# A change to a kernel

A Trainium2 kernel in raw Bass. Each change is traced through the code before it is run; then its result is given, and at the end why.

## The inputs

From the reference program:

~~~python
kernel_name = 'mk_flamingo_gated_d2_seqx_r8_148d83'
~~~

The reference program's inputs, by name, type and shape:

~~~text
x: float32 [8, 128, 512]
ctx_4096: float32 [8, 128, 512]
pos_BxS2: int32 [8, 128]
mask_BxSxS2_ik0: int32 [8, 128, 128]
g_xattn: float32 [2]
g_ffn: float32 [2]
L0_xattn_Wq: float32 [512, 4096]
L0_xattn_Wk: float32 [512, 1024]
L0_xattn_Wv: float32 [512, 1024]
L0_xattn_Wo: float32 [4096, 512]
L0_ffn_W_q: int32 [512, 512]
L0_ffn_scales: float32 [512, 8]
L0_ffn_zeros: float32 [512, 8]
L0_ffn_mask: int32 [512, 512]
L0_ffn_scale2: float32 [512, 1]
L0_ffn_bias: float32 [512]
L1_xattn_Wq: float32 [512, 512]
L1_xattn_bq: float32 [512]
L1_xattn_Wk: float32 [512, 512]
L1_xattn_bk: float32 [512]
L1_ffn_gate_w: float32 [32, 512]
L1_ffn_expert_w: float32 [32, 512, 512]
L1_ffn_expert_b: float32 [32, 512]
~~~

## The kernel

This version passes the check below. Parts that the changes do not touch are left out, as marked.

~~~python
import concourse.bass as bass
from concourse import mybir
from contextlib import ExitStack
F32 = mybir.dt.float32
F32R = mybir.dt.float32r
I32 = mybir.dt.int32
U32 = mybir.dt.uint32
I8 = mybir.dt.int8
ALU = mybir.AluOpType
ACT = mybir.ActivationFunctionType
AX = mybir.AxisListType
P = 128
NB = 8
S = 128
T = NB * S
E = 512
KC = E // P
# ... lines 18 to 20 left out
NX = 32
# ... lines 22 to 26 left out
def wait(engine, semaphore, g, per, count):
    assert per + count > 0
    value = g * per + count
    if not (isinstance(g, int) and value <= 0):
        engine.wait_ge(semaphore, value)
def program(nc, a, out):
    root = ExitStack()
    with root:
        def sb(name, shape, dt=F32, ctx=root):
            return ctx.enter_context(nc.sbuf_tensor(name, shape, dt))
        def sem(name):
            return root.enter_context(nc.semaphore(name))
        x = sb("x", [P, NB, E])
        xT_hi = sb("xT_hi", [P, KC, T], F32R)
        xT_lo = sb("xT_lo", [P, KC, T], F32R)
        cT_hi = sb("cT_hi", [P, KC, T], F32R)
        cT_lo = sb("cT_lo", [P, KC, T], F32R)
# ... lines 44 to 49 left out
        psum = [root.enter_context(nc.psum_tensor(f"bank{i}", [P, 512], F32)) for i in range(8)]
        TILES = range(NB)
# ... lines 52 to 91 left out
        def product(out_, hi, lo, r_hi, r_lo, start, stop):
            nc.tensor.matmul(out_, hi, r_hi, start=start, stop=False)
            nc.tensor.matmul(out_, hi, r_lo, start=False, stop=False)
            return nc.tensor.matmul(out_, lo, r_hi, start=False, stop=stop)
# ... lines 96 to 125 left out
        def keys_values_upper(act, g):
            wait(act, kv_in, g, 32, 32)
            nc.scalar.activation(wk_hi[:, :, :], raw_k[:, :, :], ACT.Copy).then_inc(wkv_hi_s, 1)
            nc.scalar.activation(wv_hi[:, :, :], raw_v[:, :, :], ACT.Copy).then_inc(wkv_hi_s, 1)
        PAIR = 2 * S
        FIRST_ON_PE = (0, 1)
        proj_mm = sem("proj_mm")
# ... lines 133 to 139 left out
        with ExitStack() as ctx:
# ... lines 141 to 149 left out
            in_small, in_pos, in_mask = (sem(f"in_{n}") for n in ("small", "pos", "mask"))
            in_x, in_ctx = ([sem(f"in_{n}{half}") for half in range(2)] for n in ("x", "ctx"))
            in_rot = sem("in_rot")
            pos_step, rot_turned, ctx_hi = (sem(n) for n in ("pos_step", "rot_turned", "ctx_hi"))
            with nc.Block() as block:
# ... lines 155 to 172 left out
                def _(pool):
# ... lines 174 to 176 left out
                    for t in TILES:
                        pool.indirect_dma_start(
                            out=rotary[:, t, :], out_offset=None, in_=a["rotary"],
                            in_offset=bass.IndirectOffsetOnAxis(ap=pos_row[:, t:t + 1], axis=0)).then_inc(in_rot, 16)
# ... lines 181 to 188 left out
                def _(act):
# ... lines 190 to 205 left out
                    for c in range(KC):
                        act.wait_ge(in_ctx[c // 2], 16)
                        nc.scalar.activation(cT_hi[:, c, :], ctx_raw[:, c, :], ACT.Copy).then_inc(ctx_hi, 1)
# ... lines 209 to 211 left out
                def _(dve):
                    dve.wait_ge(in_pos, 16)
                    nc.vector.tensor_scalar(pos_neg[:, :], pos_raw[:, :], 0.0, float(MAX_POS), ALU.is_lt, ALU.mult).then_inc(pos_step, 1)
                    dve.wait_ge(pos_step, 1)
                    nc.vector.tensor_tensor(pos_wrapped[:, :], pos_raw[:, :], pos_neg[:, :], ALU.add).then_inc(pos_step, 1)
                    dve.wait_ge(pos_step, 2)
                    nc.vector.tensor_scalar(pos_row[:, :], pos_wrapped[:, :], 0.0, float(MAX_POS - 1), ALU.max, ALU.min).then_inc(pos_step, 1)
# ... lines 219 to 238 left out
                def _(pe):
# ... lines 240 to 250 left out
                    for item in FIRST_ON_PE:
                        pe.wait_ge(wq_lo_s, item + 1)
                        project_queries(item % 2, psum[item], slice(0, PAIR)).then_inc(proj_mm, 1)
        with phaseA as ctx:
# ... lines 255 to 266 left out
            gatepost = sb("gatepost", [P, 1], ctx=ctx)
# ... lines 268 to 272 left out
            wo_hi_s, wo_lo_s = sem("wo_hi_done"), sem("wo_lo_done")
            rope_mul, rope_add, rope_sum = (sem(n) for n in ("rope_mul", "rope_add", "rope_sum"))
            v_mm, v_kept, v_turned, v_hi_s, v_lo_s = (sem(n) for n in ("v_mm", "v_kept", "v_turned", "v_hi_done", "v_lo_done"))
            score_mm, score_kept, score_max, exp_done, inv_done, probs_done = (
                sem(n) for n in ("score_mm", "score_kept", "score_max", "exp_done", "inv_done", "probs_done"))
            pT_mm, pT_hi_s, pT_lo_s = sem("pT_mm"), sem("pT_hi_done"), sem("pT_lo_done")
            o_mm, o_hi_s, o_lo_s = sem("o_mm"), sem("o_hi_done"), sem("o_lo_done")
            y_mm, y_added = sem("y_mm"), sem("y_added")
# ... lines 281 to 307 left out
            with nc.Block() as block:
                @block.sync
                def _(sp):
                    def load_out(g):
                        sp.wait_ge(wq_lo_s, 2 * g + 2)
                        sp.dma_start(raw_big[:, :], a["wo"][bass.ds(g, 1)].rearrange("o p n -> p (o n)")).then_inc(big_in, 16)
                    with sp.Fori(1, KVH) as g:
                        sp.wait_ge(wkv_lo_s, 2 * g)
                        sp.dma_start(raw_k[:, :, :], a["wk"][bass.ds(g, 1)].rearrange("o p c n -> p (o c) n")).then_inc(kv_in, 16)
                        sp.dma_start(raw_v[:, :, :], a["wv"][bass.ds(g, 1)].rearrange("o p c n -> p (o c) n")).then_inc(kv_in, 16)
                        sp.wait_ge(wo_lo_s, GR * g)
                        sp.dma_start(raw_big[:, :], a["wq"][bass.ds(g, 1)].rearrange("o p n -> p (o n)")).then_inc(big_in, 16)
                        load_out(g)
                @block.gpsimd
                def _(pool):
                    def out_weights(g):
                        for h in range(GR):
                            wait(pool, wo_hi_s, g, GR, h + 1)
                            nc.gpsimd.tensor_tensor(wo_lo[:, h, :], raw_big[:, h * E:(h + 1) * E],
                                                    wo_hi[:, h, :].bitcast(F32), ALU.subtract).then_inc(wo_lo_s, 1)
                    def item_sum(g, item):
# ... lines 329 to 331 left out
                        if key:
                            nc.gpsimd.tensor_tensor(straight[:, k, :], straight[:, k, :], turned[:, k, :], ALU.add).then_inc(rope_add, 1)
                            wait(pool, rope_add, g, 2, item % ITEMS - 1 + (2 if item >= ITEMS else 0))
                            nc.gpsimd.tensor_tensor(dst, straight[:, k, :], key_scale[:, :].broadcast_to([P, 512]), ALU.mult).then_inc(rope_sum, 1)
                        else:
                            nc.gpsimd.tensor_tensor(dst, shaped(straight[:, k, :], key), shaped(turned[:, k, :], key), ALU.add).then_inc(rope_sum, 1)
# ... lines 338 to 365 left out
                def _(act):
                    def out_weights(g):
                        wait(act, big_in, g, 32, 32)
                        wait(act, y_mm, g, UNITS, 0)
                        for h in range(GR):
                            nc.scalar.activation(wo_hi[:, h, :], raw_big[:, h * E:(h + 1) * E], ACT.Copy).then_inc(wo_hi_s, 1)
# ... lines 372 to 378 left out
                    def probs_upper(g, u):
                        wait(act, pT_mm, g, UNITS, u + 1)
                        wait(act, o_mm, g, UNITS, u - 1)
                        nc.scalar.activation(pT_hi[:, u % 2, :], bank_pT[:, :], ACT.Copy).then_inc(pT_hi_s, 1)
                    def out_upper(g, u):
                        wait(act, o_mm, g, UNITS, u + 1)
                        wait(act, y_mm, g, UNITS, u - 1)
                        nc.scalar.activation(oT_hi[:, u % 2, :, :], bank_o[:, :].rearrange("p (h t) -> p h t", h=GR), ACT.Copy).then_inc(o_hi_s, 1)
                    def keep_values(g, half):
                        wait(act, v_mm, g, 2, half + 1)
                        nc.scalar.activation(vT[:, half * HALF:(half + 1) * HALF], bank_v[:, :], ACT.Copy).then_inc(v_kept, 1)
                    def values_upper(g):
                        for half in range(2):
                            wait(act, v_turned, g, 2, half + 1)
                            nc.scalar.activation(v_hi[:, 4 * half:4 * half + 4, :], bank_v[:, :].rearrange("p (b d) -> p b d", b=4),
                                                 ACT.Copy).then_inc(v_hi_s, 1)
# ... lines 395 to 423 left out
                def _(dve):
                    def item_products(g, item):
# ... lines 426 to 432 left out
                        for src, dst in ((slice(0, 64), slice(64, 128)), (slice(64, 128), slice(0, 64))):
                            last = nc.vector.tensor_tensor(shaped(turned[dst, k, :], key), shaped(bank[src, :], key),
                                                           spread_over(sinT[src, tok], key), ALU.mult)
                        last.then_inc(rope_mul, 1)
                    def keep_scores(g, u):
# ... lines 438 to 444 left out
                        nc.vector.tensor_reduce(negmax[:, u, :], filled[:, u, :, :], AX.X, ALU.max, negate=True).then_inc(score_max, 1)
# ... lines 446 to 448 left out
                    def probs_rest(g, u):
                        wait(dve, pT_hi_s, g, UNITS, u + 1)
                        nc.vector.tensor_tensor(pT_lo[:, u % 2, :], bank_pT[:, :], pT_hi[:, u % 2, :].bitcast(F32), ALU.subtract).then_inc(pT_lo_s, 1)
                    def out_rest(g, u):
                        wait(dve, o_hi_s, g, UNITS, u + 1)
                        nc.vector.tensor_tensor(oT_lo[:, u % 2, :, :], bank_o[:, :].rearrange("p (h t) -> p h t", h=GR),
                                                oT_hi[:, u % 2, :, :].bitcast(F32), ALU.subtract).then_inc(o_lo_s, 1)
                    def add_out(g, u):
                        wait(dve, y_mm, g, UNITS, u + 1)
                        nc.vector.scalar_tensor_tensor(x[:, u % UNITS, :], bank_y[:, :], gates[:, 0:1], x[:, u % UNITS, :], ALU.mult, ALU.add).then_inc(y_added, 1)
                    def values_rest(g):
                        for half in range(2):
                            wait(dve, v_hi_s, g, 2, half + 1)
                            rows = slice(4 * half, 4 * half + 4)
                            nc.vector.tensor_tensor(v_lo[:, rows, :], bank_v[:, :].rearrange("p (b d) -> p b d", b=4),
                                                    v_hi[:, rows, :].bitcast(F32), ALU.subtract).then_inc(v_lo_s, 1)
# ... lines 465 to 492 left out
                def _(pe):
# ... lines 494 to 543 left out
                    def attend(g, u):
# ... lines 545 to 548 left out
                        product(bank_o[:, :], v_hi[:, u % UNITS, :], v_lo[:, u % UNITS, :], pT_hi[:, u % 2, :], pT_lo[:, u % 2, :], True, True).then_inc(o_mm, 1)
                    def project_out(g, u):
                        wait(pe, o_lo_s, g, UNITS, u + 1)
                        wait(pe, y_added, g, UNITS, u)
                        for h in range(GR):
                            if u == 0:
                                wait(pe, wo_lo_s, g, GR, h + 1)
                            mm = product(bank_y[:, :], oT_hi[:, u % 2, h, :], oT_lo[:, u % 2, h, :], wo_hi[:, h, :], wo_lo[:, h, :], h == 0, h == GR - 1)
                        mm.then_inc(y_mm, 1)
                    def group(g):
                        for step, u, items, turn, att, out_unit in steps(g):
# ... lines 560 to 575 left out
                            if turn is not None:
                                turn_probs(g, turn)
# ... lines 578 to 581 left out
                    with pe.Fori(1, KVH - 1) as g:
                        group(g)
                    group(KVH - 1)
                    group(KVH)
        words = sb("words", [P, 2, KC, E], I32)
        last_xn = words[:, :, :, :].bitcast(F32).rearrange("p a c n -> p (a c) n")
        logitsT = sb("logitsT", [NX, T])
        logits = sb("logits", [P, NB, NX])
        best = sb("best", [P, NB, 8])
# ... lines 591 to 597 stand in the diff
        pair_codes = sb("pair_codes", [P, TOP, NB])
        m_in = sem("m_in")
        xn_rows = nc.dram_tensor("xn_rows", [T, E], F32, kind="Internal").ap()
        rows_out = sem("rows_out")
        with ExitStack() as ctx:
            xn = sb("xn1", [P, 2, E], ctx=ctx)
            wint, wmask = words[:, 0, :, :], words[:, 1, :, :]
            scales = sb("scales", [P, KC, NG], ctx=ctx)
            zeros = sb("zeros", [P, KC, NG], ctx=ctx)
            scale2 = sb("scale2", [P, KC], ctx=ctx)
            weight = sb("weight", [P, KC, E], ctx=ctx)
            wT_hi, wT_lo = (sb(f"wT_{n}", [P, KC, E], F32R, ctx) for n in ("hi", "lo"))
            bias = sb("bias", [P, E], ctx=ctx)
            summed = sb("summed", [P, 2, E], ctx=ctx)
            w_hi, w_lo = (sb(f"l1_w_{n}", [P, KC, E], F32R, ctx) for n in ("hi", "lo"))
            b1 = sb("l1_bias", [P, 2, KC], ctx=ctx)
            c_raw = sb("l1_ctx", [P, NB, E], ctx=ctx)
            k1 = sb("l1_k", [P, KC, T], ctx=ctx)
# ... lines 616 to 622 left out
            SC1 = float(E) ** -0.5
            f_words, f_small, f_float, f_deq, f_turned, f_hi, f_lo, f_mm, f_sum, f_added = (
                sem(f"f_{n}") for n in ("words", "small", "float", "deq", "turned", "hi", "lo", "mm", "sum", "added"))
            g_bias, g_ctx, g_gate = (sem(f"g_in_{n}") for n in ("bias", "ctx", "gate"))
            (g_whi, g_wlo, g_mm, g_kept, g_smm, g_max, g_nb, g_exp, g_inv, g_turned, g_pkept, g_omm, g_added) = (
                sem(f"g_{n}") for n in ("whi", "wlo", "mm", "kept", "smm", "max", "nb", "exp", "inv", "turned",
                                        "pkept", "omm", "added"))
            m_ghi, m_glo, m_log, m_logk, m_lturn, m_lkept = (sem(f"m_{n}") for n in ("ghi", "glo", "log", "logk", "lturn", "lkept"))
# ... lines 631 to 636 left out
            with nc.Block() as block:
                @block.sync
                def _(sp):
                    sp.dma_start(words[:, 0, :, :], a["wint"]).then_inc(f_words, 16)
                    for dst, src in ((scales, "scales"), (zeros, "zeros"), (scale2, "scale2")):
                        sp.dma_start(dst[:], a[src]).then_inc(f_small, 16)
# ... lines 643 to 650 left out
                    for k in range(EARLY):
                        sp.dma_start(early_w[:, k, :, :], a["ew"][k]).then_inc(w_in[k], 16)
# ... lines 653 to 659 left out
                def _(pool):
                    def weights_rest(w):
                        for c in range(KC):
                            pool.wait_ge(g_whi, KC * w + c + 1)
                            nc.gpsimd.tensor_tensor(w_lo[:, :, columns(c)], loaded[:, :, columns(c)],
                                                    w_hi[:, :, columns(c)].bitcast(F32), ALU.subtract).then_inc(g_wlo, 1)
# ... lines 666 to 670 left out
                    nc.gpsimd.tensor_tensor(wide, wide,
                                            zeros[:, :, :].rearrange("p c g -> p (c g)").unsqueeze(2).broadcast_to(shape), ALU.subtract).then_inc(f_deq, 1)
# ... lines 673 to 675 left out
                    nc.gpsimd.tensor_tensor(weight[:, :, :], weight[:, :, :], scale2[:, :].unsqueeze(2).broadcast_to([P, KC, E]), ALU.mult).then_inc(f_deq, 1)
# ... lines 677 to 681 left out
                    nc.gpsimd.tensor_tensor(gw_lo[:, :, :], gw[:, :, :], gw_hi[:, :, :].bitcast(F32), ALU.subtract).then_inc(m_glo, 1)
                @block.scalar
                def _(act):
                    def weights_upper(w):
# ... lines 686 to 688 left out
                        for c in range(KC):
                            nc.scalar.activation(w_hi[:, :, columns(c)], loaded[:, :, columns(c)], ACT.Copy).then_inc(g_whi, 1)
                    def keep(i):
                        w, c, half = item(i)
# ... lines 693 to 703 left out
                    def probs_kept(n):
                        act.wait_ge(g_turned, n + 1)
                        nc.scalar.activation(l1pT[:, :], psum[5][:, :], ACT.Copy).then_inc(g_pkept, 1)
                    def logits_kept(n):
                        act.wait_ge(m_log, n + 1)
                        nc.scalar.activation(logitsT[:, half_of(n)], psum[5][0:NX, :], ACT.Copy).then_inc(m_logk, 1)
                        act.wait_ge(m_lturn, n + 1)
                        nc.scalar.activation(logits[:, 4 * n:4 * n + 4, :], psum[2 + n][:, 0:4 * NX].rearrange("p (t e) -> p t e", t=4),
                                             ACT.Copy).then_inc(m_lkept, 1)
# ... lines 713 to 716 left out
                    nc.scalar.activation(weight[:, :, :], wint, ACT.Copy).then_inc(f_float, 1)
# ... lines 718 to 721 left out
                    nc.scalar.activation(loaded[:, :, :], wmask, ACT.Copy).then_inc(f_float, 1)
# ... lines 723 to 728 left out
                    for c in range(KC):
                        act.wait_ge(f_turned, c + 1)
                        nc.scalar.activation(wT_hi[:, c, :], psum[4 + c][:, :], ACT.Copy).then_inc(f_hi, 1)
                    weights_upper(1)
                    act.wait_ge(g_gate, 16)
                    nc.scalar.activation(gw_hi[:, :, :], gw[:, :, :], ACT.Copy).then_inc(m_ghi, 1)
# ... lines 735 to 763 left out
                def _(dve):
# ... lines 765 to 772 left out
                    for c in range(KC):
                        dve.wait_ge(f_hi, c + 1)
                        nc.vector.tensor_tensor(wT_lo[:, c, :], psum[4 + c][:, :], wT_hi[:, c, :].bitcast(F32), ALU.subtract).then_inc(f_lo, 1)
                    def add_forward(t):
                        dve.wait_ge(f_mm, t + 1)
                        nc.vector.tensor_tensor(summed[:, t % 2, :], psum[4 + t % 2][:, :], bias[:, :], ALU.add).then_inc(f_sum, 1)
                        dve.wait_ge(f_sum, t + 1)
                        nc.vector.scalar_tensor_tensor(x[:, t, :], summed[:, t % 2, :], gates[:, 2:3], x[:, t, :], ALU.mult, ALU.add).then_inc(f_added, 1)
# ... lines 781 to 802 left out
                    def softmax_parts(n):
                        dve.wait_ge(g_smm, n + 1)
                        nc.vector.tensor_reduce(l1max[:, :], psum[4][:, :].rearrange("p (b k) -> p b k", b=4), AX.X, ALU.max).then_inc(g_max, 1)
# ... lines 806 to 812 left out
                    def add_attended(n):
                        for b in range(4):
                            dve.wait_ge(g_omm, 4 * n + b + 1)
                            nc.vector.scalar_tensor_tensor(x[:, 4 * n + b, :], psum[6 + b % 2][:, :], l1scale[:, b:b + 1], x[:, 4 * n + b, :],
                                                           ALU.mult, ALU.add).then_inc(g_added, 1)
# ... lines 818 to 844 left out
                def _(pe):
                    def project(i):
                        w, c, half = item(i)
# ... lines 848 to 850 left out
                        if w and c == 0:
                            pe.wait_ge(ln_lo, 2 * NB + 4 * (half + 1))
# ... lines 853 to 948 left out
                    route(0)
                    turn_logits(0)
                    for t in HALVES[1]:
                        norm_turn(pe, 3, t, last_xn)
                    route(1)
                    turn_logits(1)
        EXTRA = (TOP * T - 1) // P
        SLOTS = NX + EXTRA
# ... lines 957 to 968 stand in the diff
            wts = sb("wts", [P, TOP, NB], ctx=ctx)
            onehot = sb("onehot", [P, TOP, NB, NX], ctx=ctx)
            at_place = xT_hi[:, 0:2, :].rearrange("p c (j n) -> p (c j) n", n=P)
            in_slot = xT_lo[:, 0:2, :].rearrange("p c (j n) -> p (c j) n", n=P)[:, :, 0:COLUMNS]
            chosen = xT_hi[:, 2, 0:NB * NX].rearrange("p (t e) -> p t e", e=NX)
            chosen_upto = xT_hi[:, 3, 0:NB * NX].rearrange("p (t e) -> p t e", e=NX)
            before = xT_lo[:, 2, 0:P]
            ones = xT_lo[:, 3, 0:P]
            weighted = sb("weighted", [P, TOP, NB, NX], ctx=ctx)
            combT = logitsT[:, :].rearrange("e (t p) -> e t p", p=P)
            rank = sb("rank", [P, NB + 1, NX], I32, ctx)
            rank_full, rank_rest = (sb(n, [P, NB + 1, NX], I32, ctx) for n in ("rank_full", "rank_rest"))
# ... lines 981 to 983 left out
            over = sb("over", [P, NB, NX], ctx=ctx)
            slot = sb("slot", [P, NB, NX], ctx=ctx)
            comb = over
            place_of_pair, slot_of_pair = (sb(n, [P, TOP, NB], ctx=ctx) for n in ("place_of_pair", "slot_of_pair"))
            passed = sb("passed", [P, 16, NX], ctx=ctx)
            owner = sb("owner", [P, 16], ctx=ctx)
            owner_at = sb("owner_at", [P, 17], I32, ctx)
            place_row = sb("place_row", [P, SLOTS], I32, ctx)
# ... lines 992 to 1032 stand in the diff
                    sp.dma_start(before_raw, a["before"]).then_inc(m_const, 16)
# ... lines 1034 to 1059 stand in the diff
                                     picked.rearrange("(c t p) e -> p c t e", c=TOP, p=P)[:, :, t, :]).then_inc(y_in[t], 16)
                    for first, last in ((0, 3), (3, 6), (6, 8)):
                        sp.wait_ge(y_added2, TOP * last)
                        sp.dma_start(out[:, first:last, :], x[:, first:last, :]).then_inc(m_out, 16)
                    sp.wait_ge(m_out, 16 * 3)
# ... lines 1065 to 1134 stand in the diff
                    nc.vector.tensor_tensor(diff[:, :], best[:, :, 1], best[:, :, 0], ALU.subtract).then_inc(diff_ready, 1)
                    done = [0]
                    def step(op):
                        done[0] += 1
                        op.then_inc(m_step, 1)
                    def ready():
                        dve.wait_ge(m_step, done[0])
                    def over_experts(ap):
                        return ap.unsqueeze(1).broadcast_to([P, NB, NX])
# ... lines 1144 to 1153 left out
                    ready()
# ... lines 1155 to 1157 left out
                    ready()
                    nc.vector.tensor_tensor(chosen, onehot[:, 0, :, :], onehot[:, 1, :, :], ALU.add).then_inc(chosen_ready, 1)
                    step(nc.vector.tensor_tensor(tile_sums[:, 0, 4:, :], onehot[:, 0, :, :], onehot[:, 1, :, :], ALU.add))
                    ready()
                    for n in range(3):
                        src, dst, by = n % 2, (n + 1) % 2, 1 << n
                        total = chosen_upto if n == 2 else tile_sums[:, dst, 4:, :]
                        step(nc.vector.tensor_tensor(total, tile_sums[:, src, 4:, :], tile_sums[:, src, 4 - by:4 + NB - by, :], ALU.add))
                        ready()
                    nc.vector.memset(gatepost[:, 0:1], 0.0).then_inc(chosen_ready, 1)
                    dve.wait_ge(m_rank, 1)
# ... lines 1169 to 1177 left out
                    for n in range(5):
                        src, dst, by = n % 2, (n + 1) % 2, 1 << n
# ... lines 1180 to 1183 left out
                    summed_to = upto[:, 1, 16:]
# ... lines 1185 to 1187 left out
                    ready()
                    step(nc.vector.tensor_tensor(over[:, :, :], full[:, 0:NB, :], over_experts(ahead[:, :]), ALU.add))
                    step(nc.vector.tensor_reduce(place_of_pair[:, :, :], weighted[:, :, :, :], AX.X, ALU.add))
                    ready()
                    nc.vector.tensor_tensor(at_place, number(P), by_pair(place_of_pair[:, :, :], P), ALU.is_equal).then_inc(m_built, 1)
                    step(nc.vector.tensor_tensor(over[:, :, :], over[:, :, :], over_experts(experts), ALU.subtract))
                    ready()
                    step(nc.vector.scalar_tensor_tensor(over[:, :, :], full[:, 0:NB, :], 0.0, over[:, :, :], ALU.is_gt, ALU.mult))
                    ready()
                    step(nc.vector.tensor_tensor(slot[:, :, :], over[:, :, :], over_experts(experts), ALU.add))
                    ready()
                    for k in range(TOP):
                        step(nc.vector.tensor_tensor(weighted[:, k, :, :], onehot[:, k, :, :], slot[:, :, :], ALU.mult))
                    ready()
                    step(nc.vector.tensor_reduce(slot_of_pair[:, :, :], weighted[:, :, :, :], AX.X, ALU.add))
                    ready()
                    step(nc.vector.tensor_tensor(in_slot, number(COLUMNS), by_pair(slot_of_pair[:, :, :], COLUMNS), ALU.is_equal))
                    ready()
                    nc.vector.tensor_tensor(in_slot, in_slot.bitcast(F32), by_pair(pair_codes[:, :, :], COLUMNS), ALU.mult).then_inc(m_built, 1)
                    dve.wait_ge(m_exp, 1)
                    step(nc.vector.tensor_scalar_add(edp1[:, :], ediff[:, :], 1.0))
                    ready()
                    step(nc.vector.reciprocal(wts[:, 0, :], edp1[:, :]))
                    ready()
                    step(nc.vector.tensor_tensor(wts[:, 1, :], wts[:, 0, :], ediff[:, :], ALU.mult))
                    ready()
                    step(nc.vector.tensor_scalar(wts[:, :, :], wts[:, :, :], gates[:, 3:4], None, ALU.mult))
                    ready()
                    for k in range(TOP):
                        step(nc.vector.tensor_tensor(weighted[:, k, :, :], onehot[:, k, :, :], over_tokens(wts[:, k, :]), ALU.mult))
                    ready()
                    nc.vector.tensor_tensor(comb[:, :, :], weighted[:, 0, :, :], weighted[:, 1, :, :], ALU.add).then_inc(comb_ready, 1)
                    dve.wait_ge(m_laid, 1)
                    step(nc.vector.tensor_scalar(nobody[:, :], psum[2][:, 0:SLOTS], 0.0, float(NOWHERE + 1), ALU.is_equal, ALU.mult))
# ... lines 1222 to 1255 stand in the diff
                        for c in range(TOP):
                            if c:
                                dve.wait_ge(y_added2, 2 * t + 1)
                            nc.vector.scalar_tensor_tensor(x[:, t, :], chosen_y[:, c, t, :], wts[:, c, t:t + 1], x[:, t, :],
                                                           ALU.mult, ALU.add).then_inc(y_added2, 1)
                @block.tensor
                def _(pe):
                    pe.wait_ge(exact, 2)
                    pe.wait_ge(chosen_ready, 1)
                    nc.tensor.matmul(psum[3][:, 0:NB * NX], before, chosen.rearrange("p t e -> p (t e)"),
                                     start=True, stop=False, skip_group_check=True)
                    pe.wait_ge(chosen_ready, 2)
                    nc.tensor.matmul(psum[3][:, NX:(NB + 1) * NX], ones, chosen_upto.rearrange("p t e -> p (t e)"),
                                     start=False, stop=True, skip_group_check=True).then_inc(m_rank, 1)
                    pe.wait_ge(m_built, 2)
# ... lines 1271 to 1316 stand in the diff
    import numpy as np
    import concourse.bacc as bacc
    from concourse.bass_utils import run_bass_kernel_spmd
    def chunked(w):
        w = np.asarray(w)
        return w.reshape(-1, P, w.shape[1]).transpose(1, 0, 2)
    inv = (1.0 / np.float32(10000.0) ** (np.arange(0, D, 2, dtype=np.float32) / np.float32(D))).astype(np.float32)
    angle = np.arange(MAX_POS, dtype=np.float32)[:, None] * inv[None, :]
    cos, sin = np.cos(angle), np.sin(angle)
    wq = np.asarray(L0_xattn_Wq).reshape(KC, P, KVH, GR * D)
    wo = np.asarray(L0_xattn_Wo).reshape(KVH, GR, D, E)
    layout = {
        "x": np.asarray(x).transpose(1, 0, 2),
        "ctxT": np.asarray(ctx_4096).reshape(T, KC, P).transpose(2, 1, 0),
        "ctx": np.asarray(ctx_4096).transpose(1, 0, 2),
        "pos": np.asarray(pos_BxS2).T,
# ... lines 1333 to 1335 left out
        "wo": wo.transpose(0, 2, 1, 3).reshape(KVH, P, GR * E),
# ... lines 1337 to 1342 left out
        "scale2": np.asarray(L0_ffn_scale2).reshape(KC, P).T,
        "fbias": np.asarray(L0_ffn_bias),
        "wq1": chunked(np.asarray(L1_xattn_Wq).T),
        "wk1": chunked(np.asarray(L1_xattn_Wk).T),
        "b1": np.stack([np.asarray(L1_xattn_bk).reshape(KC, P).T, np.asarray(L1_xattn_bq).reshape(KC, P).T], axis=1),
        "gw": chunked(np.asarray(L1_ffn_gate_w).T),
        "ew": np.asarray(L1_ffn_expert_w).transpose(0, 2, 1).reshape(NX, KC, P, E).transpose(0, 2, 1, 3),
# ... lines 1350 to 1364 left out
~~~

## The check

Each version is built for the chip and then run in the instruction-level simulator with its race detector on. The run must end, and the outputs must be finite and agree with the reference within bounds. A version can fail by a data race, a semaphore race, a deadlock, NaN or inf, wrong values, a read of memory that it has not written, or a refusal by the build. The simulator fills memory that was never written with NaN and refuses most reads of bytes that still belong to an earlier tile.

## Change 1, to the kernel above

~~~diff
--- before.py
+++ after.py
@@ -591,7 +591,7 @@
         best_at = sb("best_at", [P, NB, 8], U32)
         m_best = sem("m_best")
         EARLY = 2
-        RING = 8
+        RING = 9
         early_w = sb("early_w", [P, EARLY, KC, E])
         w_in = [sem(f"w_in{k}") for k in range(RING)]
         numbers = sb("numbers", [P, P])
@@ -957,12 +957,13 @@
         COLUMNS = SLOTS + SLOTS % 2
         LANES = 4
         ALWAYS = NX + LANES
-        ROUNDS = -(-ALWAYS // RING)
+        TAKEN = 8
         NOWHERE = 4 * T
         picked = nc.dram_tensor("picked", [TOP * T, E], F32, kind="Internal").ap()
         with ExitStack() as ctx:
             late_w = sb("late_w", [P, RING - EARLY, KC, E], ctx=ctx)
             def expert_weights(k):
+                k = k % RING
                 return early_w[:, k, :, :] if k < EARLY else late_w[:, k - EARLY, :, :]
             bestf = sb("bestf", [P, NB, TOP], ctx=ctx)
             diff, ediff, edp1 = (sb(n, [P, NB], ctx=ctx) for n in ("diff", "ediff", "edp1"))
@@ -992,41 +993,38 @@
             place_token = sb("place_token", [P, SLOTS], I32, ctx)
             nobody = sb("nobody", [P, SLOTS], ctx=ctx)
             eb = sb("eb", [NX, E], ctx=ctx)
-            taken = sb("taken", [P, RING, E], ctx=ctx)
-            takenT = sb("takenT", [P, LANES, KC, P], ctx=ctx)
+            taken = sb("taken", [P, TAKEN, E], ctx=ctx)
+            def turned_hi(k):
+                return xT_hi[:, :, (k % TAKEN) * P:(k % TAKEN + 1) * P]
+            def turned_lo(k):
+                return xT_lo[:, :, (k % TAKEN) * P:(k % TAKEN + 1) * P]
+            def expert_hi(k):
+                return cT_hi[:, :, (k % 2) * E:(k % 2 + 1) * E]
+            def expert_lo(k):
+                return cT_lo[:, :, (k % 2) * E:(k % 2 + 1) * E]
             before_raw, ones_raw = taken[:, 4, 0:P], taken[:, 5, 0:P]
             tile_sums = taken[:, 6:8, 0:(4 + NB) * NX].rearrange("p k (t e) -> p k t e", e=NX)
             result = loaded
             chosen_y = late_w[:, 0:4, :, :].rearrange("p k c n -> p (k c) n").rearrange("p (k t) n -> p k t n", k=TOP)
-            take_at = sb("take_at", [P, RING], I32, ctx)
-            give_at = sb("give_at", [P, LANES], I32, ctx)
             gatepost = sb("gatepost3", [P, 2], ctx=ctx)
-            zero = sb("zero", [P, 1], ctx=ctx)
-            m_const, m_step, m_exp, m_rank, m_built, m_laid, m_cT, m_cTk, m_bmm, m_badd, m_out = (
-                sem(f"m_{n}") for n in ("const", "step", "exp", "rank", "built", "laid", "cT", "cTk", "bmm", "badd", "out"))
+            blank, m_const, m_step, m_exp, m_rank, m_built, m_laid, m_cT, m_cTk, m_bmm, m_badd, m_out = (
+                sem(f"m_{n}") for n in ("blank", "const", "step", "exp", "rank", "built", "laid", "cT", "cTk", "bmm", "badd", "out"))
             rows_ready, tokens_ready, owners_ready, constants, chosen_ready, diff_ready, comb_ready = (
                 sem(n) for n in ("rows_ready", "tokens_ready", "owners_ready", "constants", "chosen_ready", "diff_ready", "comb_ready"))
-            t_in = [sem(f"t_in{k}") for k in range(RING)]
+            t_in = [sem(f"t_in{k}") for k in range(TAKEN)]
             y_out = [sem(f"y_out{k}") for k in range(LANES)]
-            take_set, give_set, t_turned, t_kept, e_mm, e_kept = (
-                sem(n) for n in ("take_set", "give_set", "t_turned", "t_kept", "e_mm", "e_kept"))
+            t_turned, t_hi, t_lo, w_hi_s, w_lo_s, e_half, e_mm, e_kept = (
+                sem(n) for n in ("t_turned", "t_hi", "t_lo", "w_hi_done", "w_lo_done", "e_half", "e_mm", "e_kept"))
             y_in = [sem(f"y_in{t}") for t in TILES]
             y_added2 = sem("y_added2")
             exact = sem("exact")
-            def slots(r):
-                return range(ALWAYS - RING * (ROUNDS - 1) if isinstance(r, int) and r == ROUNDS - 1 else RING)
-            REST = [divmod(s, RING) for s in range(ALWAYS, SLOTS)]
+            REST = range(ALWAYS, SLOTS)
+            def after(engine, semaphore, count):
+                if count > 0:
+                    engine.wait_ge(semaphore, count)
             def if_needed(engine):
                 extra_slots = engine.value_load(owner_at[0:1, 16:17], min_val=0, max_val=EXTRA)
                 return engine.If(extra_slots > ALWAYS - NX)
-            def lane_turn(k):
-                return k // LANES
-            def rounds(engine, one):
-                one(0)
-                with engine.Fori(1, ROUNDS - 1) as r:
-                    one(r)
-                one(ROUNDS - 1)
-            LANE_ROUND = 16 * RING // LANES
             with nc.Block() as block:
                 @block.sync
                 def _(sp):
@@ -1034,26 +1032,27 @@
                     sp.dma_start(eb[:, :], a["eb"]).then_inc(m_const, 16)
                     for k in range(EARLY, RING):
                         sp.dma_start(expert_weights(k), a["ew"][k]).then_inc(w_in[k], 16)
-                    def weights(r, k, expert):
-                        wait(sp, e_mm, r, RING, k - RING + 1)
-                        sp.dma_start(expert_weights(k), a["ew"][bass.ds(expert, 1)].rearrange("o p c n -> p (o c) n")).then_inc(w_in[k], 16)
-                    def extra_weights(r, k):
-                        n = r * RING + k - NX
-                        weights(r, k, sp.value_load(owner_at[0:1, n:n + 1], min_val=0, max_val=NX - 1))
+                    def weights(k, expert):
+                        after(sp, w_lo_s, 2 * (k - RING + 1))
+                        if isinstance(expert, int):
+                            src = a["ew"][expert]
+                        else:
+                            src = a["ew"][bass.ds(expert, 1)].rearrange("o p c n -> p (o c) n")
+                        sp.dma_start(expert_weights(k), src).then_inc(w_in[k % RING], 16)
+                    def extra_weights(k):
+                        weights(k, sp.value_load(owner_at[0:1, k - NX:k - NX + 1], min_val=0, max_val=NX - 1))
                     def given(slots):
                         for lane in range(LANES):
                             sp.wait_ge(y_out[lane], 16 * len(range(lane, slots, LANES)))
-                    STATIC = NX // RING
-                    with sp.Fori(1, STATIC) as r:
-                        for k in range(RING):
-                            weights(r, k, r * RING + k)
+                    for k in range(RING, NX):
+                        weights(k, k)
                     sp.wait_ge(owners_ready, 1)
-                    for k in slots(ROUNDS - 1):
-                        extra_weights(ROUNDS - 1, k)
+                    for k in range(NX, ALWAYS):
+                        extra_weights(k)
                     given(ALWAYS)
                     with if_needed(sp):
-                        for r, k in REST:
-                            extra_weights(r, k)
+                        for k in REST:
+                            extra_weights(k)
                         given(SLOTS)
                     for t in TILES:
                         sp.dma_start(chosen_y[:, :, t, :],
@@ -1065,70 +1064,79 @@
                 @block.gpsimd
                 def _(pool):
                     nc.gpsimd.memset(ones_raw, 1.0).then_inc(constants, 1)
-                    nc.gpsimd.memset(zero[:, :], 0.0).then_inc(constants, 1)
-                    pool.wait_ge(constants, 2)
+                    pool.wait_ge(chosen_ready, 2)
+                    nc.gpsimd.memset(taken[:, :, :], 0.0).then_inc(blank, 1)
+                    pool.wait_ge(blank, 1)
                     pool.wait_ge(rows_out, 32)
                     pool.wait_ge(tokens_ready, 1)
-                    def carry(n):
-                        nc.gpsimd.tensor_tensor(gatepost[:, n:n + 1], zero[:, :], zero[:, :], ALU.add)
-                    def take(r, k):
-                        lane = k % RING
-                        wait(pool, t_turned, r, RING, k - RING + 1)
-                        carry(0)
-                        nc.gpsimd.tensor_copy(take_at[:, lane:lane + 1], place_token[:, bass.ds(r * RING + k, 1)]).then_inc(take_set, 1)
-                        wait(pool, take_set, r, RING, k + 1)
-                        carry(1)
+                    def take(k):
+                        lane = k % TAKEN
+                        after(pool, t_turned, k - TAKEN + 1)
                         pool.indirect_dma_start(out=taken[:, lane, :], out_offset=None, in_=xn_rows,
-                                                in_offset=bass.IndirectOffsetOnAxis(ap=take_at[:, lane:lane + 1].bitcast(U32), axis=0)).then_inc(t_in[lane], 16)
-                    def give(r, k):
+                                                in_offset=bass.IndirectOffsetOnAxis(ap=place_token[:, k:k + 1].bitcast(U32), axis=0),
+                                                bounds_check=T - 1, oob_is_err=False).then_inc(t_in[lane], 16)
+                    def give(k):
                         lane = k % LANES
-                        wait(pool, e_kept, r, RING, k + 1)
-                        carry(0)
-                        nc.gpsimd.tensor_copy(give_at[:, lane:lane + 1], place_row[:, bass.ds(r * RING + k, 1)]).then_inc(give_set, 1)
-                        wait(pool, give_set, r, RING, k + 1)
-                        carry(1)
-                        pool.indirect_dma_start(out=picked, out_offset=bass.IndirectOffsetOnAxis(ap=give_at[:, lane:lane + 1].bitcast(U32), axis=0),
+                        pool.wait_ge(e_kept, k + 1)
+                        pool.indirect_dma_start(out=picked, out_offset=bass.IndirectOffsetOnAxis(ap=place_row[:, k:k + 1].bitcast(U32), axis=0),
                                                 in_=result[:, lane, :], in_offset=None, bounds_check=TOP * T - 1, oob_is_err=False).then_inc(y_out[lane], 16)
-                    for k in range(RING):
-                        take(0, k)
-                    def one(r):
-                        for k in slots(r):
-                            if not (isinstance(r, int) and RING * (r + 1) + k >= ALWAYS):
-                                take(r, k + RING)
-                            give(r, k)
-                    one(0)
-                    with pool.Fori(1, ROUNDS - 2) as r:
-                        one(r)
-                    one(ROUNDS - 2)
-                    one(ROUNDS - 1)
+                    for k in range(TAKEN):
+                        take(k)
+                    for k in range(ALWAYS):
+                        if k + TAKEN < ALWAYS:
+                            take(k + TAKEN)
+                        give(k)
                     pool.wait_ge(owners_ready, 1)
                     with if_needed(pool):
-                        for r, k in REST[:RING]:
-                            take(r, k)
-                        for r, k in REST:
-                            if RING * (r + 1) + k < SLOTS:
-                                take(r, k + RING)
-                            give(r, k)
+                        for k in REST[:TAKEN]:
+                            take(k)
+                        for k in REST:
+                            if k + TAKEN < SLOTS:
+                                take(k + TAKEN)
+                            give(k)
                 @block.scalar
                 def _(act):
                     act.wait_ge(m_const, 32)
                     nc.scalar.activation(before, before_raw, ACT.Copy).then_inc(exact, 1)
-                    act.wait_ge(constants, 2)
+                    act.wait_ge(constants, 1)
                     nc.scalar.activation(ones, ones_raw, ACT.Copy).then_inc(exact, 1)
                     act.wait_ge(diff_ready, 1)
                     nc.scalar.activation(ediff[:, :], diff[:, :], ACT.Exp).then_inc(m_exp, 1)
-                    def keep_turned(r, k):
-                        wait(act, t_turned, r, RING, k + 1)
-                        wait(act, e_mm, r, RING, k - LANES + 1)
-                        nc.scalar.activation(takenT[:, k % LANES, :, :], psum[k % 2][:, :].rearrange("p (c t) -> p c t", c=KC), ACT.Copy).then_inc(t_kept, 1)
-                    def one(r):
-                        for k in slots(r):
-                            keep_turned(r, k)
-                    rounds(act, one)
+                    def turned_upper(k):
+                        act.wait_ge(t_turned, k + 1)
+                        after(act, e_mm, k - TAKEN + 1)
+                        nc.scalar.activation(turned_hi(k), psum[k % 2][:, :].rearrange("p (c t) -> p c t", c=KC), ACT.Copy).then_inc(t_hi, 1)
+                    def expert_upper(k, half):
+                        if half == 0:
+                            act.wait_ge(w_in[k % RING], 16 + 16 * (k // RING))
+                            after(act, e_half, k - 1)
+                        else:
+                            after(act, e_mm, k - 1)
+                        rows = slice(2 * half, 2 * half + 2)
+                        nc.scalar.activation(expert_hi(k)[:, rows, :], expert_weights(k)[:, rows, :], ACT.Copy).then_inc(w_hi_s, 1)
+                    def keep_result(k):
+                        lane = k % LANES
+                        act.wait_ge(e_mm, k + 1)
+                        after(act, y_out[lane], 16 * (k // LANES))
+                        nc.scalar.activation(result[:, lane, :], psum[4 + lane][:, :], ACT.Copy).then_inc(e_kept, 1)
+                    def one(k, end):
+                        if k + 1 < end:
+                            expert_upper(k + 1, 0)
+                            turned_upper(k + 1)
+                            expert_upper(k + 1, 1)
+                        keep_result(k)
+                    expert_upper(0, 0)
+                    expert_upper(0, 1)
+                    turned_upper(0)
+                    for k in range(ALWAYS):
+                        one(k, ALWAYS)
                     act.wait_ge(owners_ready, 1)
                     with if_needed(act):
-                        for r, k in REST:
-                            keep_turned(r, k)
+                        expert_upper(ALWAYS, 0)
+                        expert_upper(ALWAYS, 1)
+                        turned_upper(ALWAYS)
+                        for k in REST:
+                            one(k, SLOTS)
                 @block.vector
                 def _(dve):
                     dve.wait_ge(m_best, 2 * NB)
@@ -1222,34 +1230,52 @@
                     ready()
                     nc.vector.scalar_tensor_tensor(place_row[:, :], psum[2][:, 0:SLOTS], -1.0, nobody[:, :], ALU.add, ALU.add).then_inc(rows_ready, 1)
                     dve.wait_ge(rows_ready, 1)
-                    nc.vector.tensor_scalar(place_token[:, :], place_row[:, :], T - 1, None, ALU.bitwise_and).then_inc(tokens_ready, 1)
+                    nc.vector.tensor_scalar(place_token[:, :], place_row[:, :], NOWHERE | (T - 1), None, ALU.bitwise_and).then_inc(tokens_ready, 1)
                     for n in range(2):
                         dve.wait_ge(m_cT, n + 1)
                         nc.vector.tensor_copy(combT[:, 4 * n:4 * n + 4, :], psum[3 + n][0:NX, :].rearrange("p (t q) -> p t q", t=4)).then_inc(m_cTk, 1)
-                    for j in range(16):
-                        last = nc.vector.tensor_scalar(passed[:, j, :], summed_to, float(j), None, ALU.is_le)
-                    step(last)
-                    ready()
-                    step(nc.vector.tensor_reduce(owner[:, :], passed[:, :, :], AX.X, ALU.add))
-                    ready()
-                    nc.vector.tensor_copy(owner_at[:, 16:17], summed_to[:, NX - 1:NX])
-                    nc.vector.tensor_scalar(owner_at[:, 0:16], owner[:, :], float(NX - 1), None, ALU.min).then_inc(owners_ready, 1)
-                    def keep_result(r, k):
-                        lane = k % LANES
-                        wait(dve, e_mm, r, RING, k + 1)
-                        wait(dve, y_out[lane], r, LANE_ROUND, 16 * lane_turn(k))
-                        nc.vector.tensor_copy(result[:, lane, :], psum[4 + lane][:, :]).then_inc(e_kept, 1)
-                    def one(r):
-                        for k in slots(r):
-                            keep_result(r, k)
-                    rounds(dve, one)
-                    for t in TILES:
+                    def turned_rest(k):
+                        dve.wait_ge(t_hi, k + 1)
+                        nc.vector.tensor_tensor(turned_lo(k), psum[k % 2][:, :].rearrange("p (c t) -> p c t", c=KC),
+                                                turned_hi(k).bitcast(F32), ALU.subtract).then_inc(t_lo, 1)
+                    def expert_rest(k, half):
+                        dve.wait_ge(w_hi_s, 2 * k + half + 1)
+                        rows = slice(2 * half, 2 * half + 2)
+                        nc.vector.tensor_tensor(expert_lo(k)[:, rows, :], expert_weights(k)[:, rows, :],
+                                                expert_hi(k)[:, rows, :].bitcast(F32), ALU.subtract).then_inc(w_lo_s, 1)
+                    def add_bias(t):
                         dve.wait_ge(m_bmm, t + 1)
                         nc.vector.tensor_tensor(x[:, t, :], psum[2 + t % 2][:, :], x[:, t, :], ALU.add).then_inc(m_badd, 1)
+                    def owners():
+                        for j in range(16):
+                            last = nc.vector.tensor_scalar(passed[:, j, :], summed_to, float(j), None, ALU.is_le)
+                        step(last)
+                        ready()
+                        step(nc.vector.tensor_reduce(owner[:, :], passed[:, :, :], AX.X, ALU.add))
+                        ready()
+                        nc.vector.tensor_copy(owner_at[:, 16:17], summed_to[:, NX - 1:NX])
+                        nc.vector.tensor_scalar(owner_at[:, 0:16], owner[:, :], float(NX - 1), None, ALU.min).then_inc(owners_ready, 1)
+                    def one(k, end):
+                        if k + 1 < end:
+                            expert_rest(k + 1, 0)
+                            turned_rest(k + 1)
+                            expert_rest(k + 1, 1)
+                    expert_rest(0, 0)
+                    expert_rest(0, 1)
+                    for t in TILES:
+                        add_bias(t)
+                    turned_rest(0)
+                    for k in range(ALWAYS):
+                        one(k, ALWAYS)
+                        if k == 1:
+                            owners()
                     dve.wait_ge(owners_ready, 1)
                     with if_needed(dve):
-                        for r, k in REST:
-                            keep_result(r, k)
+                        expert_rest(ALWAYS, 0)
+                        expert_rest(ALWAYS, 1)
+                        turned_rest(ALWAYS)
+                        for k in REST:
+                            one(k, SLOTS)
                     dve.wait_ge(m_badd, NB)
                     for t in TILES:
                         dve.wait_ge(y_in[t], 16)
@@ -1271,46 +1297,48 @@
                     for j in range(TOP * NB):
                         mm = nc.tensor.matmul(psum[2][:, 0:COLUMNS], at_place[:, j, :], in_slot[:, j, :], start=j == 0, stop=j == TOP * NB - 1)
                     mm.then_inc(m_laid, 1)
-                    def turn(r, k):
-                        lane = k % RING
-                        wait(pe, t_in[lane], r, 16, 16 + 16 * (k // RING))
-                        wait(pe, t_kept, r, RING, k - 1)
+                    def turn(k):
+                        lane = k % TAKEN
+                        pe.wait_ge(t_in[lane], 16 + 16 * (k // TAKEN))
+                        after(pe, t_lo, k - 1)
                         for c in range(KC):
                             mm = nc.tensor.transpose(psum[k % 2][:, c * P:(c + 1) * P], taken[:, lane, c * P:(c + 1) * P], ident[:, :])
                         mm.then_inc(t_turned, 1)
-                    def multiply(r, k):
+                    def multiply(k):
                         lane = k % LANES
-                        wait(pe, t_kept, r, RING, k + 1)
-                        wait(pe, w_in[k], r, 16, 16)
-                        wait(pe, e_kept, r, RING, k - LANES + 1)
+                        pe.wait_ge(t_lo, k + 1)
+                        after(pe, e_kept, k - LANES + 1)
                         for c in range(KC):
-                            mm = nc.tensor.matmul(psum[4 + lane][:, :], takenT[:, lane, c, :], expert_weights(k)[:, c, :], start=c == 0, stop=c == KC - 1)
+                            if c % 2 == 0:
+                                pe.wait_ge(w_lo_s, 2 * k + c // 2 + 1)
+                            mm = product(psum[4 + lane][:, :], turned_hi(k)[:, c, :], turned_lo(k)[:, c, :],
+                                         expert_hi(k)[:, c, :], expert_lo(k)[:, c, :], c == 0, c == KC - 1)
+                            if c == 1:
+                                mm.then_inc(e_half, 1)
                         mm.then_inc(e_mm, 1)
-                    def one(r):
-                        for k in slots(r):
-                            if not (isinstance(r, int) and RING * r + k + 1 == ALWAYS):
-                                turn(r, k + 1)
-                            multiply(r, k)
                     pe.wait_ge(comb_ready, 1)
                     for t in TILES:
                         mm = nc.tensor.transpose(psum[3 + t // 4][0:NX, (t % 4) * P:(t % 4 + 1) * P], comb[:, t, :], ident[:, :])
                         if t % 4 == 3:
                             mm.then_inc(m_cT, 1)
-                    turn(0, 0)
+                    pe.wait_ge(rows_ready, 1)
                     pe.wait_ge(m_cTk, 2)
-                    rounds(pe, one)
-                    pe.wait_ge(rows_ready, 1)
                     for t in TILES:
                         if t >= 2:
                             pe.wait_ge(m_badd, t - 1)
                         nc.tensor.matmul(psum[2 + t % 2][:, :], combT[:, t, :], eb[:, :], start=True, stop=True).then_inc(m_bmm, 1)
+                    turn(0)
+                    for k in range(ALWAYS):
+                        if k + 1 < ALWAYS:
+                            turn(k + 1)
+                        multiply(k)
                     pe.wait_ge(owners_ready, 1)
                     with if_needed(pe):
-                        turn(*REST[0])
-                        for r, k in REST:
-                            if (r, k) != REST[-1]:
-                                turn(r, k + 1)
-                            multiply(r, k)
+                        turn(ALWAYS)
+                        for k in REST:
+                            if k + 1 < SLOTS:
+                                turn(k + 1)
+                            multiply(k)
 def kernel(x, ctx_4096, pos_BxS2, mask_BxSxS2_ik0, g_xattn, g_ffn, L0_xattn_Wq, L0_xattn_Wk, L0_xattn_Wv,
            L0_xattn_Wo, L0_ffn_W_q, L0_ffn_scales, L0_ffn_zeros, L0_ffn_mask, L0_ffn_scale2, L0_ffn_bias,
            L1_xattn_Wq, L1_xattn_bq, L1_xattn_Wk, L1_xattn_bk, L1_ffn_gate_w, L1_ffn_expert_w, L1_ffn_expert_b):
~~~

### Trace

1. Hunks in order.
- H1: `RING` 8→9; nine `w_in`; `late_w` holds 7 slots.
- H2: `TAKEN = 8`; `expert_weights` takes `k % RING`.
- H3: `takenT`, `take_at`, `give_at`, `zero` go; `turned_hi/lo` alias `xT_hi/lo`, `expert_hi/lo` alias `cT_hi/lo`; new semaphores `blank, t_hi, t_lo, w_hi_s, w_lo_s, e_half`; helper `after`.
- H4 (SP): weight loads unrolled, gated by `w_lo_s`.
- H5 (Pool): memset of `taken`; gathers and scatters index `place_token`/`place_row` directly; gather gains a bounds check. ACT: upper halves and `keep_result`.
- H6 (DVE): token mask; lower halves; `add_bias` and `owners` moved.
- H7 (PE): bias matmuls moved before `turn(0)`; `multiply` uses `product`, with an `e_half` increment.

2. Constants. `TOP` is left out; `2 * t + 1` and `weighted[:, 0]`, `[:, 1]` give 2. EXTRA = 2047//128 = 15, SLOTS = 47, COLUMNS = 48, ALWAYS = 36, REST = 36..46, NOWHERE = 4096.

3. Space. `late_w` gains 4×512×4 = 8192 bytes; `takenT` frees 4×4×128×4 = 8192 bytes; `take_at`, `give_at`, `zero` free more. Semaphores: +1 `w_in`, +1 `blank`, +2 in the group of eight. No growth of note in SBUF; the semaphore total cannot be formed.

4. Weight ring. SP overwrites slot k%9 after `w_lo_s >= 2*(k-8)`. k=9: 2, so both `expert_rest(0,·)` are done, and these waited `w_hi_s` 1 and 2, covering ACT's reads. k=31: 46 covers expert 22. k=46: 76 covers expert 37. ACT waits `16 + 16*(k//9)`: k=9 gives 32 on `w_in[0]`; k=36 gives 80, the fifth load (0, 9, 18, 27, 36). One load per semaphore is in flight. DVE's read of the raw weights follows through `w_hi_s`.

5. `expert_hi/lo` slots k%2. Half 0 of expert k waits `e_half >= k-1`: for k=2, multiply(0) chunks 0 and 1 have finished, the only readers of rows 0:2 besides `expert_rest(0,0)`, which those matmuls waited on. Half 1 waits `e_mm >= k-1`. DVE's write of `expert_lo` follows ACT's through `w_hi_s >= 2k+half+1`. `c == 1` and `c == 3` are different matmuls, so each carries one increment; the Trainium skill, "TensorE: Matmul & The Clock Gate", states that matmuls complete in program order. First write, k=0: `cT` was last used in an earlier block.

6. Is `at_place`/`in_slot`/`before`/`ones`/`chosen` still read when `turned_hi(0)` lands in `xT_hi`? Chain: `m_laid` → DVE `place_token` → `tokens_ready` → gather → `t_in` → `turn(0)` → `t_turned`. The `m_rank` matmuls precede `m_laid` on PE. Reuse of slot k%8 waits `e_mm >= k-7`. Both are ordered. The writers are F32R outputs of ACT and DVE, and `product` gets F32R on all four operands.

7. The memset of all of `taken` waits only `chosen_ready >= 2`. Is ACT's read of `before_raw` (row 4) and `ones_raw` (row 5) finished by then?
- ACT: `act.wait_ge(m_const, 32)`, copy `before_raw`, `exact` 1; `act.wait_ge(constants, 1)`, copy `ones_raw`, `exact` 2.
- The only printed waiter on `exact` is PE: `pe.wait_ge(exact, 2)`.
- `chosen_ready` is raised by DVE twice: on `chosen` and on `memset(gatepost[:, 0:1], 0.0)`. The printed DVE waits before these are `m_best` and `m_step`; `dve.wait_ge(m_rank, 1)`, which would carry `exact`, comes after the second increment.
- Lines 1144–1153 and 1155–1157 are left out. They may hold a wait on `m_const`; a wait on `exact` has no printed sign.
- In the old code row 4 was first overwritten by a gather behind `tokens_ready`, which lies behind `exact` through PE. The new memset lies ahead of that chain.
- So on the printed lines nothing orders Pool's write of rows 4 and 5 after ACT's reads, nor after SP's DMA write into `before_raw`. Pool's own `memset(ones_raw)` also loses its `pool.wait_ge(constants, 2)`, leaving two Pool writes to row 5 without a wait.
- `m_best` needs care: it is waited at the start of this block and incremented in a part left out, most likely the previous block, and carries nothing about ACT's copies here. The DMA of `before` has about 2 µs of fixed cost, and DVE's run to `chosen_ready` 2 is roughly a dozen small operations, so real overlap is possible too.
This is an unordered write against read and against a DMA write in SBUF.

8. `tile_sums` (rows 6, 7): the last reader is followed by `ready()` before the gatepost memset, so `chosen_ready` 2 covers it. That wait protects rows 6–7 only.

9. Gather. Empty places get row -1+0+4097 = 4096; mask 4096|1023 keeps 4096, above `T - 1`, skipped with `oob_is_err=False`; the row keeps zeros or an earlier gather, finite. Real rows up to 2047 mask to the token. `give` reads `place_row`, ordered through `tokens_ready`, which follows `rows_ready`. Scatter of empty rows is dropped as before. `take(k+8)` waits `t_turned >= k+1`; PE waits `16+16*(k//8)`, k=36 on lane 4: 80, fifth use.

10. PSUM. `turn(k)` into bank k%2 waits `t_lo >= k-1`; DVE reads after ACT through `t_hi`. Bias matmuls use banks 2, 3 after `rows_ready` and `m_cTk` 2; DVE's `place_row` read of bank 2 is covered. Bank 4 (`combT` second half) is covered by `m_cTk` 2 before multiply(0). `multiply(k)` waits `e_kept >= k-3`. `keep_result` waits `y_out >= 16*(k//4)`: k=4 gives 16, k=46 gives 176.

11. Deadlock. ACT: upper(0,0), (0,1), turned(0) needs `turn(0)`, which follows bias matmul 7, needing `m_badd` 6; DVE does `add_bias` after `expert_rest(0,·)`, available. one(0): upper(1,·), turned(1), keep(0). one(1): upper(2,0) needs `e_half` 1; turned(2) needs turn(2), needing `t_lo` 1; upper(2,1) needs `e_mm` 1; multiply(1) needs `t_lo` 2, `w_lo_s` 4, all issued in one(0). Pool: take(8) needs `t_turned` 1, give(0) `e_kept` 1. `owners()` runs at k=1, before SP needs it at 32. In the branch, turn(36) needs take(36), issued first. No cycle shows.

12. `chosen_y` overwrites `late_w` after `given`, which follows every `e_kept` and so every `w_lo_s`. `owner_at[16]` is written one instruction ahead of the increment, as a whole unchanged group; readers wait `owners_ready`.

13. Weighing. The rings, banks and counts close. The open place is the memset of `taken` against the DMA into `before_raw` and ACT's reads of rows 4 and 5, met at the very start of the last block, before any expert work. The race detector is expected to report it; only a wait in the left-out DVE lines covering `exact` would close it. The forecast is a data race.

Verdict before the run: it fails with a data race (chance of passing: 27 in 100).

### Result

The version failed with a data race.

~~~text
RaceCondition: Single-core race (core 0)
WRITE(taken) without proper synchronization with prior op READ(taken) which is Activation instruction #573, but this WRITE is only synchronized with Activation instructions through #571.
Prior Instruction I-5078 : ACT Activation wait:S[constants]>=1 out=[dt.float32r@xT_lo_set+3072:[[4096, 128], [1, 128]]] in=[dt.float32@taken_set+2560:[[4096, 128], [1, 128]], 0, 1, 0] func=ActivationFunctionType.Copy  update:S[exact]++1
Current Instruction I-4688 :  PL Memset wait:S[chosen_ready]>=2 out=[dt.float32@taken_set:[[4096, 128], [1, 4096]]] mode=Const constant=0  update:S[m_blank]++1
~~~

## Trying a fix

Step 7 found it: Pool's memset I-4688 waits only on `chosen_ready`, while Activation #573, I-5078, reads `taken` row 5 (2560 = 5 × 512); synchronization reaches #571. A repair can supply `exact` at 2, which also covers the row 4 copy and, through `m_const`, its DMA.

~~~diff
--- before.py
+++ after.py
@@ -1066,4 +1066,5 @@
                     nc.gpsimd.memset(ones_raw, 1.0).then_inc(constants, 1)
                     pool.wait_ge(chosen_ready, 2)
+                    pool.wait_ge(exact, 2)
                     nc.gpsimd.memset(taken[:, :, :], 0.0).then_inc(blank, 1)
                     pool.wait_ge(blank, 1)
~~~

Pool now passes `exact` 2 only after both Activation copies, so rows 4 and 5 are free; `chosen_ready` 2 still frees rows 6 and 7. Activation needs only `constants` 1, raised earlier by Pool, and `m_const`, so no cycle forms. No space or semaphore is added. The rings and banks recount cleanly, but the first stop hid everything later, such as the out-of-range gathers and the numerical bounds, and left-out lines keep some risk. Chance of passing: 85 in 100.

The patched version passed the check.

The run confirms that the wait on `exact` at 2 removes the race, and the patch cures the fault; the patched version was not run on a chip. All of change 1 stays. Pool's memset of the other rows and columns now waits for the two copies too, an overlap given up. Moving the memset behind `pool.wait_ge(tokens_ready, 1)` would also order it, since that wait follows `m_laid`; no run tested this.

## Why change 1 failed

The rule comes from the Trainium skill, "Trainium Architecture — The Big Picture": engines run in parallel and are ordered only by semaphores. In the original kernel the first overwrite of row 5 after ACT's read was a gather behind `tokens_ready`, which follows `m_laid` and so `pe.wait_ge(exact, 2)`.

A chip could be harmed (not run): a late ACT copy would read zeros into `ones`, and the ranks in `psum[3]` would be wrong.

The trace in hindsight. Step 7 decided it, and its reading of the order holds. It left open a wait in the left-out DVE lines and guessed the origin of `m_best`; step 2 inferred `TOP`. The message settles that no left-out wait covers ACT's read of row 5. By its numbers ACT's read of row 4, the copy just before #573, is not covered either; it names nothing about step 7's two other pairs: the DMA into `before_raw` and the two Pool writes to row 5. In the patched version `exact` at 2 orders all of them: ACT's copies follow `m_const` and `constants`, and the memset follows both copies. Its pass supports steps 4 to 6 and 9 to 12 in the simulator, for the slots that these inputs reach; whether the `if_needed` branch (slots 36 to 46) ran is not shown.

To carry over. When a change adds or moves a write to a buffer that also carries aliased views (here a whole-tile memset over `before_raw`, `ones_raw` and `tile_sums`), list each alias's writer and readers. Check that every access meant to come before the new write is ordered before it, directly or through other waits, or that the write's range leaves those bytes out.
